# Two-GNN-layer kernel: 64-byte SBUF placement, layer-0 feed-forward phase normalising one chunk earlier, and hardware loops for the first layer-1 attention phase

A Trainium2 kernel in raw Bass, reviewed for correctness before it was run.

## The reference

~~~python
import numpy as np
import jax
import jax.numpy as jnp
def _softmax(x, axis=-1):
    return jax.nn.softmax(x, axis=axis)
def _gelu(x):
    return jax.nn.gelu(x, approximate=True)
def _silu(x):
    return jax.nn.silu(x)
def _sigmoid(x):
    return jax.nn.sigmoid(x)
def _layernorm(x, axis=-1, eps=1e-05):
    m = jnp.mean(x, axis=axis, keepdims=True)
    v = jnp.var(x, axis=axis, keepdims=True)
    return (x - m) / jnp.sqrt(v + eps)
def _scatter_add(tgt, idx, src, axis=0):
    return tgt.at[idx].add(src)
def _segment_sum(src, seg, n):
    return jax.ops.segment_sum(src, seg, n)
kernel_name = 'mk_adj_seq_d2_adj_r2_edc3fb'
def setup_inputs(seed: int=0):
    np.random.seed(seed)
    _w = jnp.asarray
    def _rec_inputs():
        import jax
        import jax.numpy as jnp
        _gk = jax.random.key(seed)
        x = -0.0002928 + 1 * jax.random.normal(jax.random.fold_in(_gk, 1), (64, 128, 256), jnp.float32)
        _a = jax.random.bernoulli(jax.random.fold_in(_gk, 2), 0.015625, (64, 128, 128))
        _a = jnp.logical_or(_a, jnp.swapaxes(_a, -1, -2))
        _a = jnp.logical_or(_a, jnp.eye(128, dtype=bool))
        _af = _a.astype(jnp.float32)
        adj = _af
        return (x, adj)
    x, adj = _rec_inputs()
    def _L0_gnn_setup():
        import jax, jax.numpy as jnp
        import numpy as np
        import math
        D_MODEL = 256
        NHEAD = 8
        HEAD_DIM = D_MODEL // NHEAD
        LN_EPS = 1e-05
        def _layernorm(x, g, b):
            mu = jnp.mean(x, axis=-1, keepdims=True)
            var = jnp.mean(jnp.square(x - mu), axis=-1, keepdims=True)
            return (x - mu) * jax.lax.rsqrt(var + LN_EPS) * g + b
        key = jax.random.key(seed)
        ks = jax.random.split(key, 12)
        B, N, D = (4, 1024, D_MODEL)
        s = 1.0 / math.sqrt(D)
        inp = {'hidden': jax.random.normal(ks[0], (B, N, D), jnp.float32), 'adjacency': (jax.random.uniform(ks[1], (B, N, N)) > 0.98).astype(jnp.float32), 'Wq': jax.random.normal(ks[2], (D, D), jnp.float32) * s, 'bq': jnp.zeros((D,), jnp.float32), 'Wk': jax.random.normal(ks[3], (D, D), jnp.float32) * s, 'bk': jnp.zeros((D,), jnp.float32), 'Wv': jax.random.normal(ks[4], (D, D), jnp.float32) * s, 'bv': jnp.zeros((D,), jnp.float32), 'Wo': jax.random.normal(ks[5], (D, D), jnp.float32) * s, 'bo': jnp.zeros((D,), jnp.float32), 'g1': jnp.ones((D,), jnp.float32), 'b1': jnp.zeros((D,), jnp.float32), 'g2': jnp.ones((D,), jnp.float32), 'b2': jnp.zeros((D,), jnp.float32), 'Wf1': jax.random.normal(ks[6], (D, 4 * D), jnp.float32) * s, 'bf1': jnp.zeros((4 * D,), jnp.float32), 'Wf2': jax.random.normal(ks[7], (4 * D, D), jnp.float32) * (1.0 / math.sqrt(4 * D)), 'bf2': jnp.zeros((D,), jnp.float32)}
        return inp
    _L0_gnn_all = _L0_gnn_setup()
    _L0_gnn_in = {k: v for k, v in _L0_gnn_all.items() if k in ('Wq', 'bq', 'Wk', 'bk', 'Wv', 'bv', 'Wo', 'bo', 'g1', 'b1', 'g2', 'b2', 'Wf1', 'bf1', 'Wf2', 'bf2')}
    del _L0_gnn_all
    def _L1_gnn_setup():
        import jax, jax.numpy as jnp
        import numpy as np
        EPS = 1e-06
        ALPHA = 0.2
        def layer_norm(x, g, b):
            mu = jnp.mean(x, axis=-1, keepdims=True)
            var = jnp.mean(jnp.square(x - mu), axis=-1, keepdims=True)
            return (x - mu) * jax.lax.rsqrt(var + EPS) * g + b
        def graph_attention(x, bias, W, a_src, a_dst):
            B, N, D = x.shape
            H, Dh = a_src.shape
            h = jnp.einsum('bnd,dhk->bhnk', x, W.reshape(D, H, Dh))
            s = jnp.einsum('bhnk,hk->bhn', h, a_src)
            t = jnp.einsum('bhnk,hk->bhn', h, a_dst)
            e = jax.nn.leaky_relu(s[:, :, :, None] + t[:, :, None, :], ALPHA)
            e = e + bias[:, None, :, :]
            attn = jax.nn.softmax(e, axis=-1)
            out = jnp.einsum('bhij,bhjk->bhik', attn, h)
            return out.transpose(0, 2, 1, 3).reshape(B, N, H * Dh)
        key = jax.random.key(seed)
        ks = jax.random.split(key, 8)
        B, N, D, H = (2, 1024, 256, 8)
        Dh = D // H
        sc = 1.0 / np.sqrt(D)
        return {'x': jax.random.normal(ks[0], (B, N, D), jnp.float32), 'bias': jax.random.normal(ks[1], (B, N, N), jnp.float32), 'W1': jax.random.normal(ks[2], (D, D), jnp.float32) * sc, 'a_src1': jax.random.normal(ks[3], (H, Dh), jnp.float32) * sc, 'a_dst1': jax.random.normal(ks[4], (H, Dh), jnp.float32) * sc, 'g1': jnp.ones((D,), jnp.float32), 'b1': jnp.zeros((D,), jnp.float32), 'W2': jax.random.normal(ks[5], (D, D), jnp.float32) * sc, 'a_src2': jax.random.normal(ks[6], (1, D), jnp.float32) * sc, 'a_dst2': jax.random.normal(ks[7], (1, D), jnp.float32) * sc, 'g2': jnp.ones((D,), jnp.float32), 'b2': jnp.zeros((D,), jnp.float32)}
    _L1_gnn_all = _L1_gnn_setup()
    _L1_gnn_in = {k: v for k, v in _L1_gnn_all.items() if k in ('W1', 'a_src1', 'a_dst1', 'g1', 'b1', 'W2', 'a_src2', 'a_dst2', 'g2', 'b2')}
    del _L1_gnn_all
    return {'x': x, 'adj': adj, 'L0_gnn_Wq': _L0_gnn_in['Wq'], 'L0_gnn_bq': _L0_gnn_in['bq'], 'L0_gnn_Wk': _L0_gnn_in['Wk'], 'L0_gnn_bk': _L0_gnn_in['bk'], 'L0_gnn_Wv': _L0_gnn_in['Wv'], 'L0_gnn_bv': _L0_gnn_in['bv'], 'L0_gnn_Wo': _L0_gnn_in['Wo'], 'L0_gnn_bo': _L0_gnn_in['bo'], 'L0_gnn_g1': _L0_gnn_in['g1'], 'L0_gnn_b1': _L0_gnn_in['b1'], 'L0_gnn_g2': _L0_gnn_in['g2'], 'L0_gnn_b2': _L0_gnn_in['b2'], 'L0_gnn_Wf1': _L0_gnn_in['Wf1'], 'L0_gnn_bf1': _L0_gnn_in['bf1'], 'L0_gnn_Wf2': _L0_gnn_in['Wf2'], 'L0_gnn_bf2': _L0_gnn_in['bf2'], 'L1_gnn_W1': _L1_gnn_in['W1'], 'L1_gnn_a_src1': _L1_gnn_in['a_src1'], 'L1_gnn_a_dst1': _L1_gnn_in['a_dst1'], 'L1_gnn_g1': _L1_gnn_in['g1'], 'L1_gnn_b1': _L1_gnn_in['b1'], 'L1_gnn_W2': _L1_gnn_in['W2'], 'L1_gnn_a_src2': _L1_gnn_in['a_src2'], 'L1_gnn_a_dst2': _L1_gnn_in['a_dst2'], 'L1_gnn_g2': _L1_gnn_in['g2'], 'L1_gnn_b2': _L1_gnn_in['b2']}
def reference(x, adj, L0_gnn_Wq, L0_gnn_bq, L0_gnn_Wk, L0_gnn_bk, L0_gnn_Wv, L0_gnn_bv, L0_gnn_Wo, L0_gnn_bo, L0_gnn_g1, L0_gnn_b1, L0_gnn_g2, L0_gnn_b2, L0_gnn_Wf1, L0_gnn_bf1, L0_gnn_Wf2, L0_gnn_bf2, L1_gnn_W1, L1_gnn_a_src1, L1_gnn_a_dst1, L1_gnn_g1, L1_gnn_b1, L1_gnn_W2, L1_gnn_a_src2, L1_gnn_a_dst2, L1_gnn_g2, L1_gnn_b2):
    import jax
    import jax.numpy as jnp
    def _L0_gnn_ref(hidden, adjacency, Wq, bq, Wk, bk, Wv, bv, Wo, bo, g1, b1, g2, b2, Wf1, bf1, Wf2, bf2):
        import jax, jax.numpy as jnp
        import numpy as np
        import math
        D_MODEL = 256
        NHEAD = 8
        HEAD_DIM = D_MODEL // NHEAD
        LN_EPS = 1e-05
        def _layernorm(x, g, b):
            mu = jnp.mean(x, axis=-1, keepdims=True)
            var = jnp.mean(jnp.square(x - mu), axis=-1, keepdims=True)
            return (x - mu) * jax.lax.rsqrt(var + LN_EPS) * g + b
        B, N, D = hidden.shape
        H, Hd = (NHEAD, HEAD_DIM)
        normed = _layernorm(hidden, g1, b1)
        q = (normed @ Wq + bq).reshape(B, N, H, Hd).transpose(0, 2, 1, 3)
        k = (normed @ Wk + bk).reshape(B, N, H, Hd).transpose(0, 2, 1, 3)
        v = (normed @ Wv + bv).reshape(B, N, H, Hd).transpose(0, 2, 1, 3)
        logits = jnp.einsum('bhnd,bhmd->bhnm', q, k) / math.sqrt(Hd)
        adj = adjacency[:, None, :, :]
        logits = logits + (2.0 * adj - 1.0)
        weights = jax.nn.softmax(logits, axis=-1)
        weights = weights * (0.25 + 0.75 * adj)
        weights = weights / jnp.maximum(weights.sum(axis=-1, keepdims=True), 1e-06)
        attended = jnp.einsum('bhnm,bhmd->bhnd', weights, v)
        attended = attended.transpose(0, 2, 1, 3).reshape(B, N, D)
        hidden = hidden + attended @ Wo + bo
        h2 = _layernorm(hidden, g2, b2)
        ff = jax.nn.gelu(h2 @ Wf1 + bf1, approximate=False) @ Wf2 + bf2
        return hidden + ff
    def _L1_gnn_ref(x, bias, W1, a_src1, a_dst1, g1, b1, W2, a_src2, a_dst2, g2, b2):
        import jax, jax.numpy as jnp
        import numpy as np
        EPS = 1e-06
        ALPHA = 0.2
        def layer_norm(x, g, b):
            mu = jnp.mean(x, axis=-1, keepdims=True)
            var = jnp.mean(jnp.square(x - mu), axis=-1, keepdims=True)
            return (x - mu) * jax.lax.rsqrt(var + EPS) * g + b
        def graph_attention(x, bias, W, a_src, a_dst):
            B, N, D = x.shape
            H, Dh = a_src.shape
            h = jnp.einsum('bnd,dhk->bhnk', x, W.reshape(D, H, Dh))
            s = jnp.einsum('bhnk,hk->bhn', h, a_src)
            t = jnp.einsum('bhnk,hk->bhn', h, a_dst)
            e = jax.nn.leaky_relu(s[:, :, :, None] + t[:, :, None, :], ALPHA)
            e = e + bias[:, None, :, :]
            attn = jax.nn.softmax(e, axis=-1)
            out = jnp.einsum('bhij,bhjk->bhik', attn, h)
            return out.transpose(0, 2, 1, 3).reshape(B, N, H * Dh)
        attn_in = layer_norm(x, g1, b1)
        attn = graph_attention(attn_in, bias, W1, a_src1, a_dst1) + x
        attn_in2 = layer_norm(attn, g2, b2)
        out = graph_attention(attn_in2, bias, W2, a_src2, a_dst2) + attn
        return out
    x = _L0_gnn_ref(x, adj, L0_gnn_Wq, L0_gnn_bq, L0_gnn_Wk, L0_gnn_bk, L0_gnn_Wv, L0_gnn_bv, L0_gnn_Wo, L0_gnn_bo, L0_gnn_g1, L0_gnn_b1, L0_gnn_g2, L0_gnn_b2, L0_gnn_Wf1, L0_gnn_bf1, L0_gnn_Wf2, L0_gnn_bf2)
    x = _L1_gnn_ref(x, adj, L1_gnn_W1, L1_gnn_a_src1, L1_gnn_a_dst1, L1_gnn_g1, L1_gnn_b1, L1_gnn_W2, L1_gnn_a_src2, L1_gnn_a_dst2, L1_gnn_g2, L1_gnn_b2)
    return x
_drawn_inputs = setup_inputs
def setup_inputs(seed=0):
    import zlib
    import numpy as np
    out = dict(_drawn_inputs(seed))
    spreads = {'L0_gnn_bq': (0.0, 0.304),
     'L0_gnn_bk': (0.0, 0.8),
     'L0_gnn_bv': (0.0, 0.1),
     'L0_gnn_bo': (0.0, 0.1),
     'L0_gnn_g1': (1.0, 0.2),
     'L0_gnn_b1': (0.0, 0.1),
     'L0_gnn_g2': (1.0, 0.2),
     'L0_gnn_b2': (0.0, 0.1),
     'L0_gnn_bf1': (0.0, 0.1),
     'L0_gnn_bf2': (0.0, 0.1),
     'L1_gnn_g1': (1.0, 0.2),
     'L1_gnn_b1': (0.0, 0.1),
     'L1_gnn_g2': (1.0, 0.2),
     'L1_gnn_b2': (0.0, 0.1)}
    factors = {'L1_gnn_a_src1': 5.222, 'L1_gnn_a_src2': 3.045}
    for name, (base, spread) in spreads.items():
        noise = np.random.default_rng([zlib.crc32(name.encode()), seed]).standard_normal(out[name].shape)
        drawn = base * np.exp(spread * noise) if base else spread * noise
        out[name] = jnp.asarray(drawn.astype(out[name].dtype))
    for name, factor in factors.items():
        out[name] = (out[name] * factor).astype(out[name].dtype)
    return out
~~~

## The kernel before

This version passed the check below.

Parts that the change does not touch are left out, as marked.

~~~python
from contextlib import ExitStack
import concourse.bass as bass
from concourse import mybir
F32 = mybir.dt.float32
F32R = mybir.dt.float32r
ALU = mybir.AluOpType
ACT = mybir.ActivationFunctionType
AX = mybir.AxisListType.X
P = 128
D = 256
KT = D // P
G = 4
W4 = G * P
H = 8
HD = D // H
HA = HD + 1
FF = 4 * D
FT = FF // P
LOGIT_SCALE = HD ** -0.5
LOG_3_4 = -0.2876820724517809
ROW_LIMIT = 4.6e28
HEAD_GROUPS = ((0, 3), (3, 3), (6, 2))
FACTOR_SHIFT = 40.0
RATIO_LIMIT = 5.5e34
FACTOR_LIMIT = 6.4e17
def wait_for(eng, sem, value):
    if isinstance(value, int) and value <= 0:
        return
    eng.wait_ge(sem, value)
def build(nc, x, adj, wq, bq, wk, bk, wv, bv, wo, bo, g1, b1, g2, b2, wf1, bf1, wf2, bf2,
          w1, as1, ad1, lg1, lb1, w2, as2, ad2, lg2, lb2, out):
    NG = x.shape[0]
    NC = NG // G
    assert x.shape[1:] == (P, D) and NC >= 4 and NC % 2 == 0
    adj_kept = nc.dram_tensor("adj_kept", [NC, P, G * P], F32, kind="Internal").ap()
    ctx = ExitStack()
    with ctx:
        def sb(name, shape, dt=F32):
            return ctx.enter_context(nc.sbuf_tensor(name, shape, dt))
        def sem(name):
            return ctx.enter_context(nc.semaphore(name))
        base_of_x = (nc.sbuf_base + 31) // 32 * 32
        x_all = sb("x_all", [P, NG * D])
        adj_in = [sb(f"adj_in{r}", [P, G, P]) for r in range(2)]
        ident = sb("ident", [P, P])
        neg_half = sb("neg_half", [P, G])
        zero_g = sb("zero_g", [P, G])
        eps_l0 = sb("eps_l0", [P, G])
        eps_l1 = sb("eps_l1", [P, G])
        whl, at_wf1 = {}, 0
        at_wq = (nc.sbuf_base + 31) // 32 * 32
        for name, kt, n in (("wq", KT, D), ("wk", KT, D), ("wv", KT, D), ("wf1", KT, FF),
                            ("wf2", FT, D), ("w1", KT, D), ("w2", KT, D + 2), ("wst1", KT, P)):
            if name == "wf1":
                at_wf1 = (nc.sbuf_base + 31) // 32 * 32
            whl[name] = [sb(f"{name}_{part}", [P, kt, n], F32R) for part in ("hi", "lo")]
        wo_sb = sb("wo_sb", [P, KT, D])
        bo_bc, bf2_bc, c1_bc, c2_bc = (sb(n, [P, D]) for n in ("bo_bc", "bf2_bc", "c1_bc", "c2_bc"))
        warm = sb("warm", [P, G])
        cols = sb("cols", [P, 40])
        bcol = sb("bcol", [P, 14])
        cb = sb("cb", [P, 1])
        turn_coef = sb("turn_coef", [P, 3])
        turn_const = sb("turn_const", [P, 3])
        own_row = sb("own_row", [P, 1])
        far_row = sb("far_row", [P, 1])
        row_sign = sb("row_sign", [P, 1])
        row_cap = sb("row_cap", [P, 1])
        half_row = sb("half_row", [P, 2])
        exp_bias = sb("exp_bias", [P, 1])
        st = sb("st", [P, G, 6])
        mv = sb("mv", [P, G, 2])
        ve = sb("ve", [P, G])
        rstd = sb("rstd", [P, G])
        neg_mr = sb("neg_mr", [P, G])
        xn = sb("xn", [P, G, D])
        xh = sb("xh", [P, KT, W4], F32R)
        xl = sb("xl", [P, KT, W4], F32R)
        REGION = 60 * 1024
        base_of_region = (nc.sbuf_base + 31) // 32 * 32
        sb("region", [P, REGION // 4 + 8])
        def overlay(base, limit):
            at = [base]
            def alloc(name, shape, dt=F32):
                t = nc.alloc_sbuf_tensor_at(name, shape, dt, offset=at[0])
                n = 4
                for d in shape[1:]:
                    n *= d
                at[0] += (n + 31) // 32 * 32
                assert at[0] <= limit, name
                return t
            return alloc
        o = overlay(base_of_x + 10 * G * D * 4, base_of_x + NG * D * 4)
        stage = {"wq": o("s_wq", [P, KT, D]), "wk": o("s_wk", [P, KT, D]), "wv": o("s_wv", [P, KT, D]),
                 "wo": wo_sb, "wf1": o("s_wf1", [P, KT, FF]), "wf2": o("s_wf2", [P, FT, D])}
        bv_col = o("bv_col", [P, KT])
        o = overlay(base_of_x + 6 * G * D * 4, base_of_x + 10 * G * D * 4)
        scaled = {"wf1": o("wf1_g", [P, KT, FF])}
        o = overlay(base_of_region, base_of_region + REGION)
        q_sb = [o(f"q{r}", [P, 2, W4]) for r in range(2)]
        k_sb = [o(f"k{r}", [P, 2, W4]) for r in range(2)]
# ... lines 102 to 111 left out
        bv_wide = o("bv_wide", [P, KT, P])
        o = overlay(base_of_region, base_of_region + REGION)
        gh = o("gh", [P, FT, W4], F32R)
        gl = o("gl", [P, FT, W4], F32R)
# ... lines 116 to 154 left out
        CA, CB, CC, CD = 0, NC, 2 * NC, 3 * NC
        BK = ctx.enter_context(nc.psum_tensor("BK", [P, 8, 512], F32))
        F = [BK[:, 6, :], BK[:, 7, :]]
        LE = BK[:, 0:4, :].rearrange("p r (q n) -> p r q n", n=P)
        O_ps = BK[:, 4, 0:H * HA].rearrange("p (h c) -> p h c", c=HA)
        ROWS_PS = F[1]
# ... lines 161 to 201 left out
        C_START, Y_START = 1, 16
        EPS = {CA: eps_l0, CB: eps_l0, CC: eps_l1, CD: eps_l1}
        def nm_count(c, first):
            return c if first == CA else c - (CC - NC)
        def xs(i, g):
            return x_all[:, bass.ds((i * G + g) * D, D)]
        def gts(i, g):
            return gt_all[:, bass.ds((i * G + g) * P, P)]
        def chunks(eng, step, n=NC):
            for i in range(n):
                step(i, i // 2, i % 2)
        turned = xn[:].rearrange("p g d -> p (g d)").rearrange("p (k a x) -> p k a x", k=KT, a=4)
        def turned_rows(kt):
            return turned[:, kt].rearrange("p a (g n) -> p g a n", g=G)
        def by_graph(t):
            return t.rearrange("p (g a n) -> p g a n", g=G, a=4)
        def hb_view(par):
            return hb[par][:].rearrange("p (g h c) -> p g h c", g=G, h=H)
        setup_at = {}
        block = ctx.enter_context(nc.Block())
        first_cols = [(g1, 8), (b1, 0), (bq, 2), (bk, 4), (bv, 6)]
        later_cols = [(g2, 10), (b2, 12), (bf1, 14), (lg1, 24), (lg2, 28), (lb1, 22), (lb2, 26)]
        @block.vector
        def _(dve):
            def stats(c, i, g):
                dve.bn_stats(st[:, g, :], xs(i, g)).then_inc(ln_st, 1)
            def aggr(c):
                for g in range(G):
                    dve.bn_aggr(mv[:, g, :], st[:, g, :]).then_inc(ln_mv, 1)
            def normalise(c, i, graphs=range(G)):
                dve.wait_ge(ln_rs, c + 1)
                wait_for(dve, ln_t, c * KT)
                for g in graphs:
                    dve.tensor_scalar(xn[:, g, :], xs(i, g), mv[:, g, 0:1], rstd[:, g:g + 1],
                                      ALU.subtract, ALU.mult).then_inc(ln_xn, 1)
            def ln_lo(c):
                for kt in range(KT):
                    dve.wait_ge(ln_xh, c * KT + kt + 1)
                    dve.tensor_tensor(xl[:, kt, :], F[kt][:], xh[:, kt, :].bitcast(F32), ALU.subtract).then_inc(ln_xl, 1)
            def block_turn(c):
                dve.wait_ge(ln_xn, (c + 1) * G)
                wait_for(dve, ln_ld, (c - CB - 1) * 256)
                blocks = xn[:].rearrange("p g (b n) -> p b g n", n=32)
                for kt in range(KT):
                    dve.transpose(tb_ln[:, 4 * kt:4 * kt + 4, :].rearrange("p b (g n) -> p b g n", g=G),
                                  blocks[:, 4 * kt:4 * kt + 4]).then_inc(ln_t, 1)
            def turned_lo(c):
                for kt in range(KT):
                    dve.wait_ge(ln_xh, c * KT + kt + 1)
                    dve.tensor_tensor(by_graph(xl[:, kt, :]), turned_rows(kt), by_graph(xh[:, kt, :].bitcast(F32)),
                                      ALU.subtract).then_inc(ln_xl, 1)
            steps = [0]
            def done(ins):
# ... lines 255 to 275 left out
            for g in range(G):
                stats(0, 0, g)
            dve.wait_ge(ln_st, G)
            aggr(0)
            setup_at["constants"] = steps[0]
# ... lines 281 to 418 left out
            def a_step(i, half, par):
                first, tail = (isinstance(i, int) and i == n for n in (0, NC))
                for pp in range(2):
# ... lines 422 to 432 left out
                    if old:
                        a_resid(*((i - 2, 1) if pp == 0 else (i - 2, 3)), s - 3)
                    if not first:
                        a_pt_out(sp, 1 - par, pp, 0)
                    if pp == 0 and not tail:
                        a_ft_out(i, par)
                    if not first:
                        a_pt_out(sp, 1 - par, pp, 1)
                    if pp == 1 and not (isinstance(i, int) and i >= NC - 1):
                        adj_turn(half + par, 1 - par)
                    if pp == 0 and not tail:
                        a_stats(i, half, par, (0, 1))
                        if isinstance(i, int) and i == 1:
# ... lines 446 to 448 left out
                    if not first:
                        a_pt_out(sp, 1 - par, pp, 2)
                        a_pt_out(sp, 1 - par, pp, 3)
                    if pp == 0 and not tail:
                        a_stats(i, half, par, (2, 3))
                        dve.wait_ge(ln_st, (i + CA + 2) * G)
                    if back:
                        a_resid(*((i - 2, 2) if pp == 0 else (i - 1, 0)), s - 2)
                    if pp == 0 and not tail:
                        aggr(i + CA + 1)
            adj_turn(0, 0)
            chunks(dve, a_step)
            a_step(NC, NC // 2, 0)
            a_norm(NG - 2)
            a_resid(NC - 1, 1, NG - 3)
            a_norm(NG - 1)
            a_resid(NC - 1, 2, NG - 2)
            a_resid(NC - 1, 3, NG - 1)
            def b_step(i, half, par):
                final = isinstance(i, int) and i == NC - 1
                nxt = 0 if final else i + 1
                for f in range(FT):
                    if f == 1:
                        dve.wait_ge(ln_st, (i + CB + 2) * G)
                    dve.wait_ge(b_gh, i * FT + f + 1)
                    dve.tensor_tensor(gl[:, f, :], gf[f % 2][:], gh[:, f, :].bitcast(F32), ALU.subtract).then_inc(b_gl, 1)
                    if f == 0:
                        dve.wait_ge(*((b_x, G) if final else (a_x, (i + 2) * G)))
                        for g in range(G):
                            stats(i + CB + 1, nxt, g)
                    if f == 1:
                        aggr(i + CB + 1)
                    if final and f == 2:
                        setup_constants()
                    if f == 3:
                        normalise(i + CB + 1, nxt)
                        if not final:
                            block_turn(i + CB + 1)
                    if final and f == 5:
                        dve.wait_ge(b_x, 3 * G)
                        dve.wait_ge(ln_mv, (CC + 1) * G)
                        for g in range(G):
                            stats(CC + 1, 1, g)
                    if final and f == 6:
                        dve.wait_ge(ln_st, (CC + 2) * G)
                        dve.wait_ge(ln_xn, (CC + 1) * G)
                        aggr(CC + 1)
                    if final and f == 7:
                        dve.wait_ge(ln_mv, (CC + 2) * G)
                        for g in range(G):
                            stats(CC + 2, 2, g)
                if final:
                    ln_lo(i + CB + 1)
                for g in range(G):
                    if g == 2 and not final:
                        turned_lo(i + CB + 1)
                    if final and g == 1:
                        row_minima(0)
                        row_shifts(0)
                        row_limits(0, 0)
                    dve.wait_ge(b_o, i * G + g + 1)
                    dve.wait_ge(b_xb, i * G + g + 1)
                    dve.tensor_tensor(xs(i, g), BK[:, 4 + g % 2, 0:D], xs(i, g), ALU.add).then_inc(b_x, 1)
                    if isinstance(i, int) and i == 0 and g < 3:
                        (setup_marks, lambda: setup_sums(0, 0), lambda: setup_sums(0, 1))[g]()
                    if isinstance(i, int) and i == 1 and g < 3:
                        (lambda: setup_scores(0), lambda: setup_sums(1, 0), lambda: setup_sums(1, 1))[g]()
                    if isinstance(i, int) and i == NC - 2 and g == 0:
                        setup_scores(1)
# ... lines 518 to 536 left out
            def far_stats(i):
                c = i + CC + 3
                wraps = isinstance(i, int) and i >= NC - 3
                nxt = i + 3 - NC if wraps else i + 3
                dve.wait_ge(ln_mv, c * G)
                if wraps:
                    dve.wait_ge(c_x, C_START + (nxt + 1) * G)
                for g in range(G):
                    stats(c, nxt, g)
            def lo_part(i, par):
                for kt in range(KT):
                    dve.wait_ge(ln_xh, (i + CC) * KT + kt + 1)
                    dve.tensor_tensor(xld[par][:, kt, :], BK[:, kt, :], xhd[par][:, kt, :].bitcast(F32), ALU.subtract).then_inc(ln_xl, 1)
            def c_scale(i, h):
                dve.wait_ge(r_q, i * 2 + h // 4 + 1)
# ... lines 552 to 585 left out
            def d_lo(i, par, kt):
                dve.wait_ge(ln_xh, (i + CD) * KT + kt + 1)
                dve.tensor_tensor(xld[par][:, kt, :], ln_bank(i, par, kt), xhd[par][:, kt, :].bitcast(F32), ALU.subtract).then_inc(ln_xl, 1)
            def c1_step(i, half, par):
                back = not (isinstance(i, int) and i == 0)
                if back:
# ... lines 592 to 597 left out
                if back:
                    c_scale(i - 1, 2)
                    c_scale(i - 1, 3)
                dve.wait_ge(ln_st, (i + CC + 3) * G)
                dve.wait_ge(ln_nm, nm_count(i + CC + 1, CC))
                if back:
                    row_shifts(i)
                aggr(i + CC + 2)
                if back and not (isinstance(i, int) and i == 1):
                    c_recip(i - 2, par)
                if back:
                    c_scale(i - 1, 4)
                    c_scale(i - 1, 5)
                if back:
                    row_limits(i, par)
                if back:
                    c_scale(i - 1, 6)
                    c_scale(i - 1, 7)
                lo_part(i + 1, 1 - par)
                dve.wait_ge(c_bq, i + 1)
                hb_out(i, par, 0)
                far_stats(i)
            chunks(dve, b_step)
            dve.wait_ge(b_x, NG)
            chunks(dve, c1_step)
            last = (NC - 1) % 2
            hb_out(NC - 1, last, 1)
            for h in range(4):
                c_scale(NC - 1, h)
            c_recip(NC - 2, 1 - last)
            for h in range(4, H):
                c_scale(NC - 1, h)
            d_lo(1, 1, 0)
            d_lo(1, 1, 1)
            c_recip(NC - 1, last)
            def c2_step(i, half, par):
                at = i if isinstance(i, int) else 2
                back, old = at >= 1, at >= 2
                more, ahead, far = (not (isinstance(i, int) and i >= NC - n) for n in (1, 2, 3))
                older = (i - 2, half - 1, par)
                prev = (i - 1, half - (1 - par), 1 - par)
                if ahead:
                    dve.wait_ge(ln_nm, nm_count(i + CD + 1, CD))
                    dve.wait_ge(ln_st, (i + CD + 3) * G)
                if old:
                    d_norms(*older, 2, 3)
                if ahead:
                    aggr(i + CD + 2)
                if far:
                    dve.wait_ge(ln_mv, (i + CD + 3) * G)
                    for g in range(G):
                        stats(i + CD + 3, i + 3, g)
                if back:
                    d_scale(i - 1, 1 - par)
                d_bias(i, par)
                if back:
                    d_norms(*prev, 0, 0)
                if more and at >= 1:
                    d_lo(i + 1, 1 - par, 0)
                    d_lo(i + 1, 1 - par, 1)
                d_cap(i)
                if back:
                    d_norms(*prev, 1, 1)
            chunks(dve, c2_step)
            d_norms(NC - 2, NC // 2 - 1, 0, 2, 3)
            d_scale(NC - 1, 1)
# ... lines 664 to 667 left out
        def _(sp):
# ... lines 669 to 709 left out
            sp.wait_ge(s_clear, 2)
            chunks(sp, a_step)
            def load_c(i, par, first):
                gate(c_gt, i - 1)
                sp.dma_start(adj_in[par][:].rearrange("p g n -> p (g n)"),
                             adj_kept[bass.ds(i, 1)].rearrange("o p n -> p (o n)")).then_inc(adj_ld[par], 16)
            def c1_step(i, half, par):
                if not (isinstance(i, int) and i == NC - 1):
                    load_c(i + 1, 1 - par, CC)
# ... lines 719 to 726 left out
                sp.dma_start(stage[name][:], kp(w)).then_inc(w_l1, 16)
            for n, a in enumerate((as1, ad1, as2, ad2)):
                sp.dma_start(a_bc[n][:], a.rearrange("h k -> (h k)").partition_broadcast(P)).then_inc(w_l1, 16)
            def b_step(i, half, par):
                if i < NC - 1:
                    gate(ln_t, (i + CB + 2) * KT)
                    for q in range(4):
                        for a in range(4):
                            sp.dma_start(turned[32 * q:32 * q + 32, :, a, :],
                                         tb_ln[32 * a:32 * a + 32, q:8:4, :]).then_inc(ln_ld, 16)
            chunks(sp, b_step)
            load_c(0, 0, CC)
            chunks(sp, c1_step)
            chunks(sp, c2_step)
            gate(d_y, NC * G)
            sp.dma_start(out[(NC - 1) * G:NC * G].rearrange("g p d -> p g d"), y_sb[1][:]).then_inc(y_out[1], 16)
            sp.wait_ge(y_out[0], Y_START + 16 * (NC // 2))
            sp.wait_ge(y_out[1], Y_START + 16 * (NC // 2))
        @block.gpsimd
        def _(pool):
            pool.sem_inc(c_att, C_START)
            pool.sem_inc(c_x, C_START)
            pool.memset(ident[:], 0.0).then_inc(s_ident, 1)
            pool.memset(neg_half[:], -0.5).then_inc(s_ident, 1)
            pool.memset(eps_l0[:], 1e-5).then_inc(s_ident, 1)
# ... lines 752 to 758 left out
            def add_bias(i, first, bias, signal):
                for g in range(G):
                    pool.wait_ge(ln_xn, (i + first) * G + G)
                    pool.tensor_tensor(xs(i, g), xs(i, g), bias[:], ALU.add).then_inc(signal, 1)
            def setup_gain(name, gain_at):
# ... lines 764 to 768 left out
            def setup_lo(name, from_stage, hi_step):
                hi, lo = whl[name]
                n_out = stage[name].shape[2]
                pool.wait_ge(setup_act, hi_step)
                pool.tensor_tensor(lo[:, :, 0:n_out], (stage if from_stage else scaled)[name][:],
                                   hi[:, :, 0:n_out].bitcast(F32), ALU.subtract).then_inc(setup_pool, 1)
            def rstd_of(c, eps):
                pool.wait_ge(ln_mv, c * G + G)
                pool.tensor_tensor(ve[:], mv[:, :, 1], eps[:], ALU.add).then_inc(ln_ve, 1)
                pool.wait_ge(ln_ve, c + 1)
                pool.tensor_tensor(rstd[:], ve[:], neg_half[:], ALU.pow).then_inc(ln_rs, 1)
            def neg_mean_of(c, first):
                pool.wait_ge(ln_rs, c + 1)
                pool.tensor_tensor(ve[:], mv[:, :, 0], rstd[:], ALU.mult).then_inc(ln_mr, 1)
                pool.wait_ge(ln_mr, nm_count(c, first))
                pool.tensor_tensor(neg_mr[:], zero_g[:], ve[:], ALU.subtract).then_inc(ln_nm, 1)
                pool.wait_ge(ln_nm, nm_count(c, first))
            rstd_of(0, EPS[CA])
            for first, last in ((CA, NC - 1), (CB, NC - 1), (CC, NC - 1), (CD, NC - 1)):
                def norms(i, half, par, first=first):
                    final = isinstance(i, int) and i == NC - 1
                    if first == CC:
                        add_bias(i, CC, c1_bc, c_xb)
                        if not (isinstance(i, int) and i < 2):
                            residual_share(i - 2, par)
                    if first == CB:
                        add_bias(i, CB, bf2_bc, b_xb)
                    if first == CA and not (isinstance(i, int) and i == 0):
                        add_bias(i, CA, bo_bc, a_xb)
                    if first == CD:
                        add_bias(i, CD, c2_bc, d_xb)
                        if not (isinstance(i, int) and i >= NC - 2):
                            pool.wait_ge(ln_xn, (i + CD + 2) * G)
                            rstd_of(i + CD + 2, EPS[CD])
                            neg_mean_of(i + CD + 2, CD)
                    elif first == CC:
                        pool.wait_ge(ln_xn, (i + CC + 2) * G)
                        rstd_of(i + CC + 2, EPS[CC])
                        neg_mean_of(i + CC + 2, CC)
                    else:
                        if first != CB:
                            pool.wait_ge(ln_xn, (i + first + 1) * G)
                        rstd_of(i + first + 1, EPS[first + NC] if final else EPS[first])
                        if first != CB:
                            neg_mean_of(i + first + 1, first)
                    if first == CA and isinstance(i, int) and i == 0:
                        pool.wait_ge(w_ff, 32)
                        setup_gain("wf1", 10)
                        pool.wait_ge(setup_dve, setup_at["biases"])
                        add_bias(0, CA, bo_bc, a_xb)
                    if first == CA and isinstance(i, int) and i == 1:
                        setup_lo("wf1", False, 1)
                        setup_lo("wf2", True, 2)
                    if first == CB and isinstance(i, int) and i == 0:
                        pool.wait_ge(w_l1, 16 * 6)
                        setup_gain("w1", 24)
                        setup_gain("w2", 28)
                    if first == CB and isinstance(i, int) and i == 1:
                        setup_lo("w1", False, 3)
                        setup_lo("w2", False, 4)
# ... lines 829 to 837 left out
                def residual_sum(i):
                    for g in range(G):
                        pool.wait_ge(c_xb, i * G + g + 1)
                        pool.wait_ge(c_att, i * G + g + 1 + C_START)
                        pool.tensor_tensor(xs(i, g), atc[:, g, :], xs(i, g), ALU.add).then_inc(c_x, 1)
                if first == CB:
                    pool.wait_ge(a_x, NG)
                    pool.memset(sd[:], 0.0).then_inc(d_clear, 1)
                    for r in range(2):
                        pool.memset(hc[r][:, :, D:D + 1], 1.0).then_inc(d_clear, 1)
                if first == CC:
                    pool.wait_ge(setup_dve, setup_at["all"])
                    pool.wait_ge(ln_xn, (CC + 1) * G)
                    rstd_of(CC + 1, EPS[CC])
                    neg_mean_of(CC + 1, CC)
                chunks(pool, norms)
                if first == CC:
                    residual_share(NC - 2, NC % 2)
                    residual_sum(NC - 2)
                    residual_share(NC - 1, (NC - 1) % 2)
                    residual_sum(NC - 1)
        @block.scalar
        def _(act):
            def load_columns(vectors, signal):
                for vec, at in vectors:
                    n = vec.shape[0] // P
                    with nc.allow_non_contiguous_dma("a vector as columns"):
                        act.dma_start(cols[:, at:at + n], vec.rearrange("(k p) -> p k", p=P)).then_inc(signal, 16)
            load_columns(first_cols, w_cols)
            for dst, r in ((bo_bc, bo), (bf2_bc, bf2)):
                act.dma_start(dst[:], r.partition_broadcast(P)).then_inc(w_late, 16)
            load_columns(later_cols, w_late)
            def setup_hi(name, from_stage, after_pool):
                act.wait_ge(setup_pool, after_pool)
                act.wait_ge(w_ff, 32)
                act.activation(whl[name][0][:, :, 0:stage[name].shape[2]], (stage if from_stage else scaled)[name][:],
                               ACT.Copy).then_inc(setup_act, 1)
            def ln_hi(c):
# ... lines 876 to 878 left out
            def turned_hi(c):
                act.wait_ge(ln_ld, (c - CB) * 256)
                for kt in range(KT):
                    act.activation(by_graph(xh[:, kt, :]), turned_rows(kt), ACT.Copy).then_inc(ln_xh, 1)
# ... lines 883 to 886 left out
            def a_qk_out(i, par, n):
                dst = (q_sb, k_sb)[n // 2][par][:, n % 2, :]
                act.wait_ge(a_qk, i * 4 + n + 1)
                act.activation(dst, F[(n + 1) % 2][:], ACT.Identity, bias=bcol[:, n:n + 1],
                               scale=LOGIT_SCALE if n < 2 else 1.0).then_inc(a_qkev, 1)
            def a_v_out(i, par, n):
                act.wait_ge(a_v, i * 2 + n + 1)
# ... lines 894 to 904 left out
            def a_att_copy(s):
                act.wait_ge(a_at, s + 1)
                wait_for(act, a_wo, s)
                act.activation(att_t[:], AT_ps, ACT.Copy).then_inc(a_ac, 1)
            def normalise(i, first, graphs):
                if isinstance(i, int) and i == NC - 1:
                    if first == CD:
# ... lines 912 to 918 left out
                for g in graphs:
                    act.activation(xn[:, g, :], xs(nxt, g), ACT.Identity, scale=rstd[:, g:g + 1],
                                   bias=neg_mr[:, g:g + 1]).then_inc(ln_xn, 1)
            def a_step(i, half, par):
                first, tail = (isinstance(i, int) and i == n for n in (0, NC))
# ... lines 924 to 996 left out
            def gt_out(i, half, par):
                act.wait_ge(adj_ld[par], NC // 2 * 64 + (half + 1) * 16)
                act.activation(gt_all[:, bass.ds(i * W4, W4)], adj_in[par][:].rearrange("p g n -> p (g n)"), ACT.Exp).then_inc(c_gt, 1)
            def c1_step(i, half, par):
                back = not (isinstance(i, int) and i == 0)
                if back:
# ... lines 1003 to 1050 left out
            def d_exps(i, par):
                for n, (dst, at, scale) in enumerate(((b_row, 0, 0.8), (e_row, P, 1.0), (f_row, P, 0.2))):
                    act.wait_ge(d_tb, i + 1)
                    wait_for(act, d_ft, i)
                    act.activation(dst[:], T_ps[par][:, at:at + P], ACT.Exp, bias=turn_bias[:, n:n + 1], scale=scale).then_inc(d_ex, 1)
            def d_f_out(i, par):
                act.wait_ge(d_ft, i + 1)
# ... lines 1058 to 1065 left out
            def c_out_copy(i, par, k):
                first, heads = HEAD_GROUPS[k]
                if k == 0:
                    wait_for(act, c_att, (i - 1) * G + C_START)
                act.wait_ge(c_o, i * H + first + heads)
                act.activation(o_sb[par][:, :, first * HA:(first + heads) * HA],
                               BK[:, 4 + (par + k) % 2, 0:G * heads * HA].rearrange("p (g c) -> p g c", g=G), ACT.Copy).then_inc(c_ev, 1)
            act.activation(warm[:], zero_g[:], ACT.Gelu)
            act.wait_ge(a_x, NG)
            for r in range(2):
                act.wait_ge(adj_st[r], NC // 2 * 16)
            chunks(act, b_step)
            chunks(act, c1_step)
            last = (NC - 1) % 2
            c_out_copy(NC - 2, 1 - last, 1)
            c_out_copy(NC - 2, 1 - last, 2)
            normalise(0, CD, range(G))
            c_out_copy(NC - 1, last, 0)
            d_hi(1, 1, 0)
            d_hi(1, 1, 1)
            c_out_copy(NC - 1, last, 1)
            c_out_copy(NC - 1, last, 2)
            act.wait_ge(d_clear, 3)
            def c2_step(i, half, par):
                back = not (isinstance(i, int) and i == 0)
                more = back and not (isinstance(i, int) and i == NC - 1)
                if back:
                    normalise(i, CD, (0, 1))
                d_h_out(i, par, 0)
                if back:
                    normalise(i, CD, (2,))
                d_h_out(i, par, 1)
                d_columns(i, par, 0)
                if back:
                    d_f_out(i - 1, 1 - par)
                    normalise(i, CD, (3,))
                d_h_out(i, par, 2)
                d_columns(i, par, 1)
# ... lines 1104 to 1107 left out
                d_exps(i, par)
            chunks(act, c2_step)
            d_f_out(NC - 1, 1)
        @block.tensor
        def _(pe):
            def three(dst, w_hi, w_lo, m_hi, m_lo, start, stop):
                pe.matmul(dst, w_hi, m_hi, start=start, stop=False)
                pe.matmul(dst, w_hi, m_lo, start=False, stop=False)
                return pe.matmul(dst, w_lo, m_hi, start=False, stop=stop)
            def wide(dst, name, at):
                hi, lo = whl[name]
                for kt in range(KT):
# ... lines 1120 to 1129 left out
            def ln_turn(c, banks=F):
                pe.wait_ge(ln_xn, c * G + G)
                for kt in range(KT):
                    for g in range(G):
# ... lines 1134 to 1161 left out
            def setup_constants():
                pe.wait_ge(setup_dve, setup_at["scores"])
                pe.wait_ge(ln_xl, (NC - 1 + CB) * KT + 2)
                for layer, b_at in ((0, 22), (1, 26)):
                    bias_column(F[1][:, layer:layer + 1], wc[:, layer], 0, b_at)
# ... lines 1167 to 1170 left out
            def a_proj(i, n):
                wait_for(pe, *(((ln_xl, (i + CA) * KT + 2)), (ln_xl, (i + CA) * KT + 2), (a_qkev, i * 4 + 1), (a_qkev, i * 4 + 2))[n])
                wide(F[(n + 1) % 2][:], ("wq", "wk")[n // 2], (n % 2) * P).then_inc(a_qk, 1)
            def a_vproj(i, g):
# ... lines 1175 to 1284 left out
            def b_step(i, half, par):
                pe.wait_ge(ln_xl, (i + CB) * KT + 2)
                for f in range(FT):
                    wait_for(pe, b_gh, i * FT + (f - 3))
# ... lines 1289 to 1314 left out
            def d_ln_turn(i, par, kt):
                pe.wait_ge(ln_xn, (i + CD) * G + G)
                pe.wait_ge(ln_xl, (i + CD) * KT)
                for g in range(G):
                    r = pe.transpose(ln_bank(i, par, kt)[:, g * P:(g + 1) * P], xn[:, g, kt * P:(kt + 1) * P], ident[:])
                r.then_inc(ln_t, 1)
            def c_st(i, kt, par):
                pe.wait_ge(ln_xl, (i + CC) * KT + 2)
                hi, lo = whl["wst1"]
                r = three(ROWS_PS[:], hi[:, kt, :], lo[:, kt, :], xhd[par][:, kt, :], xld[par][:, kt, :], kt == 0, kt == KT - 1)
# ... lines 1325 to 1357 left out
            def c_h_out(g, par):
                r = tall(F[g // 2][:, (g % 2) * D:(g % 2 + 1) * D], "w1", g, g % 2 == 0, par)
                if g % 2 == 1:
                    r.then_inc(c_h, 1)
            def c1_step(i, half, par):
                back = not (isinstance(i, int) and i == 0)
                far = back and not (isinstance(i, int) and i == 1)
                if back:
                    pe.wait_ge(ln_xl, (i + CC) * KT + 2)
                    ratios(i - 1, 1 - par, 0)
                    pe.wait_ge(c_hb, i * 2)
# ... lines 1369 to 1377 left out
                if back:
                    c1_turn(i + 1)
                else:
                    pe.wait_ge(b_x, NG)
                row_turn(i, par)
                if back:
                    for h in range(4):
                        c_av(i - 1, 1 - par, h)
                pe.wait_ge(c_one, i + 1)
                c_h_out(2, par)
                c_h_out(3, par)
            pe.wait_ge(a_x, NG)
            pe.wait_ge(setup_act, 2)
            pe.wait_ge(setup_pool, 3)
            chunks(pe, b_step)
            pe.wait_ge(setup_act, 4)
            pe.wait_ge(setup_pool, 7)
            chunks(pe, c1_step)
            last = (NC - 1) % 2
            pe.wait_ge(ln_xl, (CD + 1) * KT)
            ratios(NC - 1, last, 0)
            for h in range(4, H):
                c_av(NC - 2, 1 - last, h)
            ratios(NC - 1, last, 1)
            for h in range(4):
                c_av(NC - 1, last, h)
            pe.wait_ge(c_hb, NC * 2)
            d_ln_turn(1, 1, 0)
            d_ln_turn(1, 1, 1)
            for h in range(4, H):
                c_av(NC - 1, last, h)
            def d_h_of(i, par, g):
# ... lines 1410 to 1416 left out
                for kt in range(KT):
                    pe.wait_ge(ln_xl, (i + CD) * KT + kt + 1)
                    r = pe.matmul(dst, xld[par][:, kt, n], hi[:, kt, :], start=False, stop=(kt == KT - 1))
                r.then_inc(d_h, 1)
# ... lines 1421 to 1426 left out
            def d_outer(i, par):
# ... lines 1428 to 1430 left out
                if not (isinstance(i, int) and i == NC - 1):
                    pe.wait_ge(ln_xl, (i + CD + 1) * KT + KT)
                for g in range(G):
                    row = slice(g * 32, g * 32 + 1)
# ... lines 1435 to 1465 left out
_INS = ['x', 'adj', 'L0_gnn_Wq', 'L0_gnn_bq', 'L0_gnn_Wk', 'L0_gnn_bk', 'L0_gnn_Wv', 'L0_gnn_bv', 'L0_gnn_Wo', 'L0_gnn_bo',
# ... lines 1467 to 1469 left out
def kernel(**inputs):
# ... lines 1471 to 1476 left out
    for name in _INS:
        a = _np.ascontiguousarray(inputs[name])
        arrays[f"in_{name}_dram"] = a
        args.append(nc.dram_tensor(f"in_{name}_dram", a.shape, _mybir.dt.from_np(a.dtype), kind="ExternalInput").ap())
    args.append(nc.dram_tensor("out_0_dram", inputs["x"].shape, _mybir.dt.float32, kind="ExternalOutput").ap())
# ... lines 1482 to 1485 left out
~~~

## The change

The feed-forward phase now computes statistics two chunks ahead. It normalises and block-transposes the next chunk right after the current chunk's low parts are taken, so the transposing DMAs finish well before the matrix engine needs them. The first layer-1 attention phase is emitted as a hardware loop per engine, with the first two steps and a short tail unrolled, which shrinks the instruction streams. Every SBUF tensor and overlay is placed on a 64-byte boundary, and the computed base addresses are rounded the same way.

~~~diff
--- before.py
+++ after.py
@@ -35,25 +35,27 @@
     adj_kept = nc.dram_tensor("adj_kept", [NC, P, G * P], F32, kind="Internal").ap()
     ctx = ExitStack()
     with ctx:
         def sb(name, shape, dt=F32):
+            if (nc.sbuf_base + 31) // 32 % 2:
+                ctx.enter_context(nc.sbuf_tensor(f"pad_{name}", [P, 8], F32))
             return ctx.enter_context(nc.sbuf_tensor(name, shape, dt))
         def sem(name):
             return ctx.enter_context(nc.semaphore(name))
-        base_of_x = (nc.sbuf_base + 31) // 32 * 32
+        base_of_x = (nc.sbuf_base + 63) // 64 * 64
         x_all = sb("x_all", [P, NG * D])
         adj_in = [sb(f"adj_in{r}", [P, G, P]) for r in range(2)]
         ident = sb("ident", [P, P])
         neg_half = sb("neg_half", [P, G])
         zero_g = sb("zero_g", [P, G])
         eps_l0 = sb("eps_l0", [P, G])
         eps_l1 = sb("eps_l1", [P, G])
         whl, at_wf1 = {}, 0
-        at_wq = (nc.sbuf_base + 31) // 32 * 32
+        at_wq = (nc.sbuf_base + 63) // 64 * 64
         for name, kt, n in (("wq", KT, D), ("wk", KT, D), ("wv", KT, D), ("wf1", KT, FF),
                             ("wf2", FT, D), ("w1", KT, D), ("w2", KT, D + 2), ("wst1", KT, P)):
             if name == "wf1":
-                at_wf1 = (nc.sbuf_base + 31) // 32 * 32
+                at_wf1 = (nc.sbuf_base + 63) // 64 * 64
             whl[name] = [sb(f"{name}_{part}", [P, kt, n], F32R) for part in ("hi", "lo")]
         wo_sb = sb("wo_sb", [P, KT, D])
         bo_bc, bf2_bc, c1_bc, c2_bc = (sb(n, [P, D]) for n in ("bo_bc", "bf2_bc", "c1_bc", "c2_bc"))
         warm = sb("warm", [P, G])
@@ -76,18 +78,18 @@
         xn = sb("xn", [P, G, D])
         xh = sb("xh", [P, KT, W4], F32R)
         xl = sb("xl", [P, KT, W4], F32R)
         REGION = 60 * 1024
-        base_of_region = (nc.sbuf_base + 31) // 32 * 32
+        base_of_region = (nc.sbuf_base + 63) // 64 * 64
         sb("region", [P, REGION // 4 + 8])
         def overlay(base, limit):
             at = [base]
             def alloc(name, shape, dt=F32):
                 t = nc.alloc_sbuf_tensor_at(name, shape, dt, offset=at[0])
                 n = 4
                 for d in shape[1:]:
                     n *= d
-                at[0] += (n + 31) // 32 * 32
+                at[0] += (n + 63) // 64 * 64
                 assert at[0] <= limit, name
                 return t
             return alloc
         o = overlay(base_of_x + 10 * G * D * 4, base_of_x + NG * D * 4)
@@ -214,8 +216,16 @@
         def turned_rows(kt):
             return turned[:, kt].rearrange("p a (g n) -> p g a n", g=G)
         def by_graph(t):
             return t.rearrange("p (g a n) -> p g a n", g=G, a=4)
+        def looped(eng, step, n=NC, tail=2):
+            for i in range(2):
+                step(i, 0, i)
+            with eng.Fori(1, (n - tail) // 2) as t:
+                step(t * 2, t, 0)
+                step(t * 2 + 1, t, 1)
+            for i in range(n - tail, n):
+                step(i, i // 2, i % 2)
         def hb_view(par):
             return hb[par][:].rearrange("p (g h c) -> p g h c", g=G, h=H)
         setup_at = {}
         block = ctx.enter_context(nc.Block())
@@ -465,26 +475,34 @@
             a_resid(NC - 1, 2, NG - 2)
             a_resid(NC - 1, 3, NG - 1)
             def b_step(i, half, par):
                 final = isinstance(i, int) and i == NC - 1
-                nxt = 0 if final else i + 1
+                c = CC if final else CB + 1 if i == 0 else i + CB + 2
                 for f in range(FT):
-                    if f == 1:
-                        dve.wait_ge(ln_st, (i + CB + 2) * G)
+                    if f == 1 and i != NC - 2:
+                        dve.wait_ge(ln_st, (c + 1) * G)
+                    if f == 6 and i == 0:
+                        dve.wait_ge(ln_st, (CB + 3) * G)
                     dve.wait_ge(b_gh, i * FT + f + 1)
                     dve.tensor_tensor(gl[:, f, :], gf[f % 2][:], gh[:, f, :].bitcast(F32), ALU.subtract).then_inc(b_gl, 1)
                     if f == 0:
                         dve.wait_ge(*((b_x, G) if final else (a_x, (i + 2) * G)))
                         for g in range(G):
-                            stats(i + CB + 1, nxt, g)
-                    if f == 1:
-                        aggr(i + CB + 1)
+                            if i != NC - 2:
+                                stats(c, c % NC, g)
+                    if f == 1 and i != NC - 2:
+                        aggr(c)
                     if final and f == 2:
                         setup_constants()
-                    if f == 3:
-                        normalise(i + CB + 1, nxt)
-                        if not final:
-                            block_turn(i + CB + 1)
+                    if f == 3 and (i == 0 or final):
+                        normalise(c, c % NC)
+                        if i == 0:
+                            block_turn(c)
+                    if f == 5 and i == 0:
+                        for g in range(G):
+                            stats(CB + 2, 2, g)
+                    if f == 6 and i == 0:
+                        aggr(CB + 2)
                     if final and f == 5:
                         dve.wait_ge(b_x, 3 * G)
                         dve.wait_ge(ln_mv, (CC + 1) * G)
                         for g in range(G):
@@ -501,8 +519,12 @@
                     ln_lo(i + CB + 1)
                 for g in range(G):
                     if g == 2 and not final:
                         turned_lo(i + CB + 1)
+                        if i < NC - 2:
+                            dve.wait_ge(ln_xl, (i + CB + 2) * KT)
+                            normalise(i + CB + 2, i + 2)
+                            block_turn(i + CB + 2)
                     if final and g == 1:
                         row_minima(0)
                         row_shifts(0)
                         row_limits(0, 0)
@@ -618,9 +640,9 @@
                 hb_out(i, par, 0)
                 far_stats(i)
             chunks(dve, b_step)
             dve.wait_ge(b_x, NG)
-            chunks(dve, c1_step)
+            looped(dve, c1_step, tail=4)
             last = (NC - 1) % 2
             hb_out(NC - 1, last, 1)
             for h in range(4):
                 c_scale(NC - 1, h)
@@ -735,9 +757,9 @@
                             sp.dma_start(turned[32 * q:32 * q + 32, :, a, :],
                                          tb_ln[32 * a:32 * a + 32, q:8:4, :]).then_inc(ln_ld, 16)
             chunks(sp, b_step)
             load_c(0, 0, CC)
-            chunks(sp, c1_step)
+            looped(sp, c1_step)
             chunks(sp, c2_step)
             gate(d_y, NC * G)
             sp.dma_start(out[(NC - 1) * G:NC * G].rearrange("g p d -> p g d"), y_sb[1][:]).then_inc(y_out[1], 16)
             sp.wait_ge(y_out[0], Y_START + 16 * (NC // 2))
@@ -804,14 +826,16 @@
                     elif first == CC:
                         pool.wait_ge(ln_xn, (i + CC + 2) * G)
                         rstd_of(i + CC + 2, EPS[CC])
                         neg_mean_of(i + CC + 2, CC)
+                    elif first == CB:
+                        for c in ((CB + 1, CB + 2) if i == 0 else () if i == NC - 2 else (CC,) if i == NC - 1 else (i + CB + 2,)):
+                            pool.wait_ge(ln_xn, c * G)
+                            rstd_of(c, EPS[CC if c == CC else CB])
                     else:
-                        if first != CB:
-                            pool.wait_ge(ln_xn, (i + first + 1) * G)
+                        pool.wait_ge(ln_xn, (i + first + 1) * G)
                         rstd_of(i + first + 1, EPS[first + NC] if final else EPS[first])
-                        if first != CB:
-                            neg_mean_of(i + first + 1, first)
+                        neg_mean_of(i + first + 1, first)
                     if first == CA and isinstance(i, int) and i == 0:
                         pool.wait_ge(w_ff, 32)
                         setup_gain("wf1", 10)
                         pool.wait_ge(setup_dve, setup_at["biases"])
@@ -849,9 +873,9 @@
                     pool.wait_ge(setup_dve, setup_at["all"])
                     pool.wait_ge(ln_xn, (CC + 1) * G)
                     rstd_of(CC + 1, EPS[CC])
                     neg_mean_of(CC + 1, CC)
-                chunks(pool, norms)
+                (looped if first == CC else chunks)(pool, norms)
                 if first == CC:
                     residual_share(NC - 2, NC % 2)
                     residual_sum(NC - 2)
                     residual_share(NC - 1, (NC - 1) % 2)
@@ -1074,9 +1098,9 @@
             act.wait_ge(a_x, NG)
             for r in range(2):
                 act.wait_ge(adj_st[r], NC // 2 * 16)
             chunks(act, b_step)
-            chunks(act, c1_step)
+            looped(act, c1_step)
             last = (NC - 1) % 2
             c_out_copy(NC - 2, 1 - last, 1)
             c_out_copy(NC - 2, 1 - last, 2)
             normalise(0, CD, range(G))
@@ -1391,9 +1415,9 @@
             pe.wait_ge(setup_pool, 3)
             chunks(pe, b_step)
             pe.wait_ge(setup_act, 4)
             pe.wait_ge(setup_pool, 7)
-            chunks(pe, c1_step)
+            looped(pe, c1_step)
             last = (NC - 1) % 2
             pe.wait_ge(ln_xl, (CD + 1) * KT)
             ratios(NC - 1, last, 0)
             for h in range(4, H):
~~~

## The check

The check is the build for the chip, then a run in the instruction-level simulator with its race detector on. The run must end, and the outputs must be finite and agree with the reference within bounds. The ways it can end:

A. it passes
B. a data race: two accesses to the same memory (SBUF, PSUM or DRAM) that nothing orders, a PSUM bank conflict among them
C. a semaphore race: a wait that different increments can meet, or an increment or clear that is not ordered with a wait and can change what the wait sees
D. deadlock or hang: instructions wait on each other for ever, whether the build finds the cycle, the simulator stops, or the run times out
E. NaN or inf turns up in an output or on the way
F. wrong values: finite, but they differ from the reference by more than the check allows
G. a read of memory that was never written or still holds another tile's data, or an access out of bounds
H. the build refuses the kernel: no space, an operand or instruction that the hardware rules do not allow, or a check of the builder such as low-precision accumulation
I. the chip stops the program with an error

## The review, before the run

Sizes: NC=16, G=4, KT=2, CA/CB/CC/CD = 0/16/32/48.

**Phase B chunk coverage.**
- Step 0 handles c=17 at f=0..3 and c=18 at f=5, f=6 and g==2.
- Steps 1..13 handle c=i+18, which is 19..31. Step 14 does none, and step 15 does c=32.
- `c % NC` gives chunks 1, 3..15 and 0, and chunk 2 is passed explicitly. Each c appears once, in order.

**Counts.**
- `ln_st` is 68 on entry. Step 0 waits for 72 and then 76, step 1 for 80, and the final step for 132. Each equals the increments issued before it.
- `rstd_of` runs for 17 and 18, then 19..31, none, then 32. `ln_rs` and `ln_ve` stay equal to c+1.

**xn, which is also `turned`.** This is the riskiest reuse.
- `normalise(i+CB+2)` overwrites the data DMAed for c=i+17. It follows `turned_lo`, which waits on both `ln_xh` increments. ACT has therefore read the data, and ACT waited for the full `ln_ld`.
- `dve.wait_ge(ln_xl, (i + CB + 2) * KT)` then retires DVE's own reads.
- The next DMA into `turned` is gated by `ln_t` for both transposes of that chunk.
- `tb_ln` reuse is guarded by `(c - CB - 1) * 256` in `block_turn`. One DMA batch is in flight at a time, and only its full count is awaited.

**st, mv, ve, rstd.**
- `stats(18)` at f=5 follows `normalise(17)`, whose `ln_rs` wait implies that `aggr(17)` finished.
- `aggr` overwrites `mv` after `block_turn` has waited for `ln_xn`.
- Pool's new `pool.wait_ge(ln_xn, c * G)` retires the previous readers of `rstd` and, through DVE's `ln_rs` wait, the previous `pow` read of `ve`.

**x_all.**
- The stats wait remains `(a_x, (i+2)*G)` although chunk i+2 is now read, so the direct threshold is one chunk short.
- DVE has already waited on `b_gh`, which ACT raises only after `act.wait_ge(a_x, NG)`. All layer-0 residual writes are therefore ordered. The old code already relied on such a path: `normalise` reads `mv` behind `ln_rs` alone.
- `add_bias(i)` waits for that chunk's `ln_xn`.

**Deadlock.**
- Pool step i posts `b_xb`, then needs `ln_xn` from DVE step i-1 (step 0: f=3) and `ln_mv` from DVE step i, f=1 (step 0: f=6).
- DVE needs the resulting `ln_rs` at g==2, or at f=3 for c=17 in step 0 and for c=32 in step 15. Pool posts it before the `w_l1` wait and before `setup_lo`. No cycle was found.
- xh and xl keep their program positions for rewriting, so earlier DMA arrival does not move those writes.

**Loops.**
- With tail 2, t=1..6 covers steps 2..13, then 14 and 15. With tail 4, t=1..5 covers 2..11, then 12..15. Steps 0 and 1 are integers.
- DVE's `wraps` starts at NC-3=13, inside its tail. Visible ACT, SP, PE and Pool special cases are 0, 1 or NC-1.
- The new integer-only tests on i sit in phase-B code, which stays unrolled. Pool reaches the CC branch before them.
- `half` equals t, so the `adj_ld` thresholds hold. The highest DVE loop stats index is chunk 14, and the highest SP load is 14.
- `C_START` keeps the visible `c_att` wait positive if its k=0 copy lags one chunk, as the calls after the loop suggest. That copy is then chunk 1 on the first loop trip and waits for 1.
- Hidden step bodies with an unguarded integer test are the remaining exposure.

**Placement.**
- A 32-byte pad is inserted exactly when the 32-byte-rounded base is an odd multiple, so the rounded-up-64 bases match the real tensors.
- Visible allocations total about 207,000 bytes per partition. The Trainium skill's SBUF page gives about 208 KiB usable, and the padding adds under 1 KiB.
- Visible overlays fit. Some region overlays are not shown, so an assertion on `limit` is possible.

Arithmetic, dtypes and PSUM use are unchanged. Epsilon is still `eps_l0` for CB and `eps_l1` for CC.

Least trust: unseen parts of `c1_step` under a symbolic index, then the unseen overlay limits.

Chances: A 74%, B 7%, C 3%, D 5%, E 1%, F 3%, G 1%, H 5%, I 1%.

Forecast: A.

## The result

The version passed the check. It also gave the right result on a Trainium2 chip.

## An earlier try

An earlier version of this change failed with a data race:

~~~text
RaceCondition: Single-core race (core 0)
WRITE(xn) without proper synchronization with prior op READ(xn) which is DVE instruction #728, but this WRITE is only synchronized with DVE instructions through #726.
Prior Instruction I-1556 : DVE TensorTensor wait:S[ln_xh]>=35 out=[dt.float32r@xl_set:[[1024, 128], [1, 512]]] in=[dt.float32@xn_set:[[1024, 128], [32, 4], [128, 4], [1, 32]], dt.float32@xh_set:[[1024, 128], [1, 512]]] op=AluOpType.subtract  update:S[ln_xl]++1
Current Instruction I-1561 : DVE TensorScalarPtr wait:S[ln_t]>=36 out=[dt.float32@xn_set:[[1024, 128], [1, 256]]] in=[dt.float32@x_all_set+2048:[[16384, 128], [1, 256]], dt.float32@mv_set:[[8, 128], [1, 1]], dt.float32@rstd_set:[[4, 128], [1, 1]]] op0=AluOpType.subtract reverse0=False op1=AluOpType.mult reverse1=False apply_transpose=False is_tensor_scalar_addr=False is_scalar_tensor_tensor=False is_tensor_tensor_scan=False negate_second_output=False  update:S[ln_xn]++1
~~~

From that version to this one:

~~~diff
--- before.py
+++ after.py
@@ -515,18 +515,19 @@
                         dve.wait_ge(ln_mv, (CC + 2) * G)
                         for g in range(G):
                             stats(CC + 2, 2, g)
                 if final:
                     ln_lo(i + CB + 1)
                 for g in range(G):
                     if g == 2 and not final:
                         turned_lo(i + CB + 1)
                         if i < NC - 2:
+                            dve.wait_ge(ln_xl, (i + CB + 2) * KT)
                             normalise(i + CB + 2, i + 2)
                             block_turn(i + CB + 2)
                     if final and g == 1:
                         row_minima(0)
                         row_shifts(0)
                         row_limits(0, 0)
                     dve.wait_ge(b_o, i * G + g + 1)
                     dve.wait_ge(b_xb, i * G + g + 1)
                     dve.tensor_tensor(xs(i, g), BK[:, 4 + g % 2, 0:D], xs(i, g), ALU.add).then_inc(b_x, 1)
~~~

## Which parts matter

Each of these was run through the same check:

- the change without its part at lines 622 to 813 (from `chunks(dve, c1_step)`) of the kernel before: passed the check

## Why

**xn between the low-part reads and the next normalise.** `turned` is a view of `xn`. At `g == 2` DVE reads it in `turned_lo(i + CB + 1)` and then writes it in `normalise(i + CB + 2, i + 2)`. The line between them decides the case: `dve.wait_ge(ln_xl, (i + CB + 2) * KT)`.

The earlier try lacked this line and failed there. Its report counts out to step i = 0:
- The read waits for `ln_xh` >= 35, which is 17*2+0+1, so it is chunk c = 17, kt = 0.
- The write waits for `ln_t` >= 36, which is 18*2, and reads `x_all` at element 2048, which is (2*4+0)*256. It is the normalise of c = 18.

The old waits did not help. `ln_t` >= 36 says that the transposes of c = 17 are done, and those came before the DMA and the reads. Being on one engine did not order read and write for the detector either, which saw DVE synchronised only through #726.

The added value for i = 0 is 36, exactly the `ln_xl` count after both low parts of c = 17. The increments stand just before the wait in the same stream and depend on nothing later, so the wait cannot hang. The inserted wait is the only change between the two tries, so it settles this point.

**Why the old place needed no such wait.** There, `normalise` ran at f = 3 of the next step, behind `dve.wait_ge(b_gh, ...)`. PE opens that step with `pe.wait_ge(ln_xl, (i + CB) * KT + 2)`, and `b_gh` presumably follows PE's products (the ACT lines are left out). Moving the write a step earlier lost that detour. Steps 0 and 15 still normalise at f = 3.

**The DMA into turned.** SP is gated by `gate(ln_t, (i + CB + 2) * KT)`, so both transposes have finished reading `xn`. Before `xn` is written again, `turned_lo` waits for both `ln_xh` increments, and ACT issued those after `act.wait_ge(ln_ld, (c - CB) * 256)`.

**rstd and ve.** Pool's step i ≥ 1, up to 13, waits for `ln_xn` = (i+18)*4 before `rstd_of(i+18)`. That is the end of the normalise of c = i+17. The part-left-out run restores the old Pool branch, along with the unrolled DVE and SP steps, and passes. In that form `rstd_of(i + CB + 1)` follows `add_bias(i, CB, ...)`, whose wait is (i+16)*4+4, the same value for the same c. Pool's new branch is therefore not needed for correctness.

**st and mv.** `stats` of the next chunk follows a `normalise` that waited for `ln_rs`, hence for `aggr`. In step 0, `aggr(CB + 2)` follows `block_turn`, which waits for `ln_xn`.

**x_all.** DVE's direct `a_x` wait is one chunk short for chunk i+2. `pe.wait_ge(a_x, NG)` and `act.wait_ge(a_x, NG)` stand before phase B, and DVE's `b_gh` wait comes first.

**Loops.** With NC = 16, `tail=4` leaves DVE steps 12 to 15 as integers, so `wraps`, which starts at 13, is seen. With `tail=2`, step 13 would be symbolic and `far_stats` would read chunk 16, past the end of `x_all` (not run). The left-out run shows that the DVE and SP loops are optional.

**Open.** No run isolates the 64-byte placement or the loops on ACT, PE and Pool. Their correctness rests on the pass, since parts of those step bodies are left out.

## On a chip

This version also gave the right result on a Trainium2 chip, so little is open for this input. The Trainium skill's VectorE page measures stale same-engine reads after writes when no semaphore stands between; it gives no measurement for a write after a read, so nothing shown says whether the earlier try would have gone wrong on the chip.

## The review in hindsight

The forecast was right. The deciding step was the xn paragraph, which named the reuse as the riskiest place and closed it with `dve.wait_ge(ln_xl, (i + CB + 2) * KT)`. The earlier try shows that without this line the check fails with a data race exactly there.

The count of `ln_st`, the one-trip-short `a_x` threshold covered by ACT's wait, and the tail of 4 against `wraps` were also worked out and agree with the pass.

Two points could have gone further. The review was right that Pool's new `ln_xn` wait orders the reuse of `rstd` and `ve`, but it did not ask whether the new branch was needed. The run without that part passes: there `rstd_of(c)` for c = 18 to 31 comes one step later, behind an `add_bias` wait for the same count. That run does not show that the wait could be dropped from the new branch, where `rstd_of` comes a step earlier. It also did not say why the old position of `normalise` needed no `ln_xl` wait.

## What to carry to other kernels

When a write moves earlier in an engine's stream, list the waits it used to stand behind and ask which of them ordered it after the reads of the same buffer. Such cover can be indirect, through another engine, as it was here, and the new place may need a direct wait. Being on the same engine is not enough for the race detector between two DVE instructions: here a DVE write after a DVE read was reported as a race until a wait on the reader's own semaphore stood between them. Compute that wait's value as the count of all increments of that semaphore up to and including those of the last read, and check that no other increment can meet it.
